# A change to a kernel

A Trainium2 kernel in raw Bass. Each change is traced through the code before it is run; then its result is given, and at the end why.

## The inputs

The reference program's inputs, by name, type and shape:

~~~text
L0_attn_x: float32 [1, 8192, 512]
L0_attn_W_qkv: float32 [512, 1536]
L0_attn_b_qkv: float32 [1536]
L0_attn_W_out: float32 [512, 512]
L0_attn_b_out: float32 [512]
L0_ffn_w_gate: int32 [1536, 512]
L0_ffn_w_up: int32 [1536, 512]
L0_ffn_w_down: int32 [512, 1536]
L0_c: float32 [1, 512]
L0_wmod: float32 [512, 3072]
~~~

## The kernel

This version passes the check below. Parts that the changes do not touch are left out, as marked.

~~~python
from collections import namedtuple
from contextlib import ExitStack
import numpy as np
import concourse.bass as bass
from concourse import mybir
F32 = mybir.dt.float32
F32R = mybir.dt.float32r
I32 = mybir.dt.int32
ALU = mybir.AluOpType
ACT = mybir.ActivationFunctionType
AX = mybir.AxisListType
P = 128
L = 8192
D = 512
HID = 1536
E = 32
C = D // P
HB = HID // P
HPC = P // E
GT = 4
GN = GT * P
NG = L // GN
UNITS = 3 * C
FT = 2 * GT
FG = L // (FT * P)
# ... lines 26 to 32 left out
B11, B21, T1, T4, T2, B22, T3 = range(7)
# ... lines 34 to 36 left out
Signals = namedtuple("Signals", "wide_ready wd_in xt_ps xf_ready a_ready y_gated y_ready y_out xr_ready state_ready ktok_ready op_ready pj_ready part_out b_ready sum_made b_high")
# ... lines 38 to 43 left out
def groups(eng, first, last, body, begin=0):
    for g in range(begin, first):
        body(g, g % 2)
    with eng.Fori(first // 2, last // 2) as pair:
        for parity in range(2):
            body(pair * 2 + parity, parity)
    for g in range(last, NG):
        body(g, g % 2)
def build(nc, x, w_qkv, b_qkv, b_cols, w_out, b_out, c_vec, c_row, w_mod, w_mod_t, ffn_words, out):
    top = ExitStack()
    with top:
        def sem(name):
            return top.enter_context(nc.semaphore(name))
# ... lines 57 to 60 left out
        x_mid = nc.dram_tensor("x_mid", (L, D), F32, kind="Internal").ap()
        gb_dram = nc.dram_tensor("gb_dram", (1, D), F32, kind="Internal").ap()
        downs = nc.dram_tensor("downs", (HB, P, D), F32, kind="Internal").ap()
        parts = nc.dram_tensor("parts", (HB, P, 8, 2, P), F32, kind="Internal").ap()
# ... lines 65 to 76 left out
        w_hi = sbuf(top, "w_hi", [P, C, 4 * D], F32R)
        w_lo = sbuf(top, "w_lo", [P, C, 4 * D], F32R)
# ... lines 79 to 111 left out
        norm = (xg, stats, mean_var, var_eps, rstd, sem("x_in"), sem("ln_chain"), sem("var_ready"),
                sem("rstd_ready"), sem("xn_ready"))
        attn, att, shared = attention(nc, top, sem, sbuf, psum, ident, gb_dram, mod_col, half_neg, w_hi, w_lo, xt_hi, xt_lo,
# ... lines 115 to 117 left out
        ffn = feed_forward(sem, later, ident, mod_col, half_neg, norm, gb_dram, parts, att, shared, x_mid, out)
        block = top.enter_context(nc.Block())
        @block.sync
        def _(sp):
            first_loads, groups_after = ffn.sync(sp)
            attn.sync(sp, first_loads)
            groups_after()
        @block.gpsimd
        def _(pool):
            low, groups_after = ffn.gpsimd(pool)
            groups_after(attn.gpsimd(pool, low))
        @block.scalar
        def _(act):
            high, groups_after = ffn.scalar(act)
            attn.scalar(act, high)
            groups_after()
        @block.vector
        def _(dve):
            sum_of, low, groups_after = ffn.vector(dve)
            groups_after(attn.vector(dve, sum_of, low))
        @block.tensor
        def _(pe):
            last_group, last_projection = attn.tensor(pe)
# ... lines 141 to 151 stand in the diff
    WQ, WK, WV, WO = 0, D, 2 * D, 3 * D
    xg, stats, mean_var, var_eps, rstd, x_in, ln_chain, var_ready, rstd_ready, xn_ready = norm
    z_exp = sbuf(s, "z_exp", [P, 2, GN])
    z_relu = sbuf(s, "z_relu", [P, 2, GN])
    kt, qt, v, r_den, probs, prod, prod_hi, prod_lo, k_sum, a_hi, a_lo = turned
    xf = sbuf(s, "xf", [P, 2, GN])
    k_past = sbuf(s, "k_past", [P, C])
    kv_diag = sbuf(s, "kv_diag", [P, C, P])
# ... lines 160 to 167 left out
    pj = psum(s, "pj", [P, 2, 512])
    sc = psum(s, "sc", [P, HPC, 512])
    num = psum(s, "num", [P, 512])
    state = psum(s, "state", [P, 512])
    y_bank, turn_bank, den_bank, x_bank = (sc[:, i, :] for i in range(HPC))
    init_done, dve_passed = sem("init_done"), sem("dve_passed")
    xr_in, y_out = [sem(f"xr_in{i}") for i in range(2)], [sem(f"y_out{i}") for i in range(2)]
    c_in, qkb_in, bv_in, w_in, wt_in = (sem("c_in"), sem("qkb_in"), sem("bv_in"), [sem(f"w_in{i}") for i in range(4)],
# ... lines 176 to 179 left out
    qk_hi, qk_lo, v_hi, v_lo, o_hi, o_lo = (sem("qk_hi"), sem("qk_lo"), sem("v_hi"), sem("v_lo"), sem("o_hi"), sem("o_lo"))
# ... lines 181 to 197 left out
    num_ready, a_ready, a_hi_ready, a_lo_ready = sem("num_ready"), sem("a_ready"), sem("a_hi_ready"), sem("a_lo_ready")
    kt_ps, ktok_ready, state_ready, kv_ready = sem("kt_ps"), sem("ktok_ready"), sem("state_ready"), sem("kv_ready")
# ... lines 200 to 206 left out
    high = [w[:, k, n * D:(n + 1) * D] for w, ks in ((w_hi, range(C)), (w_lo, range(2))) for k in ks for n in range(2)]
    high += [w_lo[:, 0, 3 * D:], w_lo[:, 1, 3 * D:]]
# ... lines 209 to 212 left out
    blocks = [columns(w_hi, 2 * D), columns(w_lo, 2 * D),
              [w_lo[:, 2 + b // 8, b % 8 * P:(b % 8 + 1) * P] for b in range(16)], columns(w_hi, 3 * D)]
    filled = [w_hi[:, :, 2 * D:3 * D], w_lo[:, :, 2 * D:3 * D], w_lo[:, 2:4, 0:2 * D], w_hi[:, :, 3 * D:]]
    flat_diag = kv_diag[:, :, :].rearrange("p c f -> p (c f)")
    shared = Shared([xg[:, t, :] for t in range(GT)] + [z[:, i, :] for z in (z_exp, z_relu) for i in range(2)],
# ... lines 218 to 224 left out
                    [num[:, :], sc[:, 0, :], sc[:, 1, :], state[:, :]])
    raw_qk = [buf[:, :, :].rearrange("p c n -> p (c n)").rearrange("p (k n) -> p k n", k=2) for buf in (kt[1], qt[1])]
# ... lines 227 to 247 left out
        bank = odd_bank(tile, t) if c % 2 else num
# ... lines 249 to 251 left out
    def sync(sp, first_loads):
# ... lines 253 to 265 left out
        def load_units(g, parity):
            wait(sp, a_ready, g * GT)
# ... lines 268 to 293 left out
        for i in range(2):
            sp.dma_start(raw_qk[i], w_qkv[2 * i * P:2 * (i + 1) * P, 0:2 * D].rearrange("(k p) n -> p k n", p=P)).then_inc(w_in[i], 16)
        sp.dma_start(qk_bias[:, :, :].rearrange("p a c -> p (a c)"), b_cols[:, 0:2 * C]).then_inc(qkb_in, 16)
        sp.dma_start(raw_v[:, :, :], w_qkv[:, WV:WV + D].rearrange("(k p) n -> p k n", p=P)).then_inc(w_in[2], 16)
        sp.dma_start(bv_row[:, :], b_qkv[2 * D:3 * D].rearrange("(a n) -> a n", a=1).broadcast_to([P, D])).then_inc(bv_in, 16)
# ... lines 299 to 303 left out
        sp.wait_ge(qk_lo, 2)
        load_rows(0, GA_MOD)
        sp.wait_ge(qk_lo, 4)
# ... lines 307 to 345 left out
    def gpsimd(pool, low):
        def rstd_of(g):
            wait(pool, var_ready, g + 1)
# ... lines 349 to 355 left out
        def prod_low(g, c):
            wait(pool, prod_hi_ready, g * C + c + 1)
            pool.tensor_tensor(out=prod_lo[:, :], in0=prod[:, :], in1=prod_hi[:, :].bitcast(F32),
                               op=ALU.subtract).then_inc(prod_lo_ready, 1)
        def a_low(tile):
            wait(pool, a_hi_ready, tile + 1)
            pool.tensor_tensor(out=a_lo[:, :], in0=a_t[:, :], in1=a_hi[:, :].bitcast(F32),
                               op=ALU.subtract).then_inc(a_lo_ready, 1)
# ... lines 364 to 372 left out
        def make_parts(g, parity, k):
# ... lines 374 to 377 left out
            pool.tensor_tensor(out=a21, in0=a11, in1=a21, op=ALU.subtract).then_inc(unit_made, 1)
            wait(pool, unit_made, made + 1)
            pool.tensor_tensor(out=a11, in0=a22, in1=a11, op=ALU.subtract).then_inc(unit_made, 1)
            wait(pool, unit_made, made + 3)
            pool.tensor_tensor(out=a12, in0=a12, in1=a11, op=ALU.subtract).then_inc(unit_made, 1)
# ... lines 383 to 390 left out
        def low_part(raw_w, at, hi_done, lo_done, k):
            pool.wait_ge(hi_done, k + 1)
            pool.tensor_tensor(out=w_lo[:, k, at:at + D], in0=raw_w[:, k, :], in1=w_hi[:, k, at:at + D].bitcast(F32),
                               op=ALU.subtract).then_inc(lo_done, 1)
# ... lines 395 to 430 left out
        pool.tensor_tensor(out=gabo_row[:, :], in0=gabo_row[:, :], in1=ga_row[:, :], op=ALU.mult).then_inc(ga_ready, 1)
        pool.wait_ge(ga_ready, 2)
        def group(g, parity):
            ahead = not isinstance(g, int) or g + 1 < NG
            two_ahead = not isinstance(g, int) or g + 2 <= NG
            n = g + 1
# ... lines 437 to 442 stand in the diff
            if ahead:
                q_times_sum(n, other, 0)
            if ahead:
                prod_low(n, 0)
            last_bias(g, 1)
            if two_ahead or last:
                rstd_of(g + 2)
            if ahead:
                q_times_sum(n, other, 1)
            last_residual(g, 1)
            if not last:
# ... lines 454 to 463 stand in the diff
            if ahead:
                q_times_sum(n, other, 2)
            last_residual(g, 2)
            if ahead:
                prod_low(n, 2)
            if not last:
# ... lines 470 to 477 left out
            if not last:
# ... lines 479 to 486 left out
    def scalar(act, high):
# ... lines 488 to 508 left out
        def exp_relu(g, n):
            kind, c = unit_of(n)
            bias, scale = qk_bias[:, 1 - kind, c:c + 1], (1.0, Q_SCALE)[kind]
            wait(act, pj_ready, g * UNITS + n + 1)
            wait(act, phi_ready, g * 2 * C + n - 1)
            act.activation(z_exp[:, n % 2, :], pj[:, n % 2, :], ACT.Relu, bias=qk_neg[:, 1 - kind, c:c + 1],
                           scale=-scale).then_inc(below_ready, 1)
            act.activation(z_relu[:, n % 2, :], pj[:, n % 2, :], ACT.Relu, bias=bias, scale=scale).then_inc(relu_ready, 1)
            wait(act, below_ready, g * 2 * C + n + 1)
            act.activation(z_exp[:, n % 2, :], z_exp[:, n % 2, :], ACT.Exp, scale=-1.0).then_inc(exp_ready, 1)
# ... lines 519 to 525 left out
        def k_rows(tile):
            wait(act, kt_ps, tile + 1)
            wait(act, state_ready, tile)
            act.activation(k_tok[:, :], turn_bank_of(tile), ACT.Copy).then_inc(ktok_ready, 1)
        def state_out(tile):
            wait(act, state_ready, tile + 1)
            act.activation(kv_diag[:, :, :].rearrange("p c f -> p (c f)"), state[:, :], ACT.Copy).then_inc(kv_ready, 1)
        def a_high(tile):
            wait(act, a_ready, tile + 1)
            wait(act, op_ready, tile)
            act.activation(a_hi[:, :], a_t[:, :], ACT.Copy).then_inc(a_hi_ready, 1)
# ... lines 537 to 544 left out
        def high_part(raw_w, i, at, hi_done, k):
            act.wait_ge(w_in[i], 16)
            act.activation(w_hi[:, k, at:at + D], raw_w[:, k, :], ACT.Copy).then_inc(hi_done, 1)
# ... lines 548 to 551 left out
        for k in range(C):
            act.wait_ge(w_in[k // 2], 16)
            act.activation(w_hi[:, k, 0:2 * D], raw_qk[k // 2][:, k % 2, :], ACT.Copy).then_inc(qk_hi, 1)
# ... lines 555 to 561 left out
        exp_relu(0, 0)
        exp_relu(0, 1)
        exp_relu(0, 2)
        prod_high(0, 0)
        exp_relu(0, 3)
        high_part(raw_o, 3, WO, o_hi, 0)
        exp_relu(0, 4)
        high_part(raw_o, 3, WO, o_hi, 1)
        exp_relu(0, 5)
# ... lines 571 to 574 left out
        exp_relu(0, 6)
# ... lines 576 to 578 left out
        exp_relu(0, 7)
# ... lines 580 to 592 left out
        def group(g, parity):
            ahead = not isinstance(g, int) or g + 1 < NG
            two_ahead = not isinstance(g, int) or g + 2 <= NG
            n = g + 1
            other = 1 - parity
            last = isinstance(g, int) and g == NG - 1
            if ahead:
# ... lines 600 to 613 stand in the diff
                exp_relu(n, 4)
                den_out(n, other, 0, den_bank)
            k_rows(g * GT + 1)
            if ahead:
                prod_high(n, 1)
            a_high(g * GT + 1)
# ... lines 620 to 622 left out
            if ahead:
                exp_relu(n, 5)
            state_out(g * GT + 1)
            if ahead:
                exp_relu(n, 6)
# ... lines 628 to 630 left out
                exp_relu(n, 7)
# ... lines 632 to 636 left out
            if last:
                evacuate(NG + 1, 0, sc[:, 1, :])
                evacuate(NG + 1, 1, sc[:, 3, :])
            a_high(g * GT + 2)
# ... lines 641 to 645 left out
            state_out(g * GT + 2)
# ... lines 647 to 654 left out
            if not last:
                k_rows(g * GT + 3)
            if last:
# ... lines 658 to 663 left out
            a_high(g * GT + 3)
# ... lines 665 to 671 left out
            if not last:
                state_out(g * GT + 3)
        groups(act, 2, NG - 2, group)
    def vector(dve, sum_of, low):
# ... lines 676 to 681 left out
        def norm_var(g):
# ... lines 683 to 690 left out
            dve.tensor_scalar(var_eps[:, 0:GT], mean_var[:, 0:GT, 1], EPS_LN, None, ALU.add).then_inc(var_ready, 1)
        def norm_x(g, tiles=range(GT)):
            wait(dve, rstd_ready, g + 1)
            for t in tiles:
                ins = dve.tensor_scalar(xg[:, t, :], xg[:, t, :], mean_var[:, t, 0:1], rstd[:, t:t + 1],
                                        ALU.subtract, ALU.mult)
            if tiles[-1] == GT - 1:
                ins.then_inc(xn_ready, 1)
        def a_low(tile):
            dve.wait_ge(a_hi_ready, tile + 1)
            dve.tensor_tensor(out=a_lo[:, :], in0=a_t[:, :], in1=a_hi[:, :].bitcast(F32),
                              op=ALU.subtract).then_inc(a_lo_ready, 1)
        def xt_low(g, parity, c):
            if isinstance(g, int) and g == NG:
                return
            wait(dve, xt_hi_done, g * C + c + 1)
            dve.tensor_tensor(out=xt_lo[parity][:, c, :], in0=xf[:, c % 2, :],
                              in1=xt_hi[parity][:, c, :].bitcast(F32), op=ALU.subtract).then_inc(xt_lo_done, 1)
# ... lines 709 to 724 left out
        def v_rows(g, parity, t):
            wait(dve, pj_ready, g * UNITS + 2 * C + t + 1)
            dve.tensor_tensor(out=v[parity][:, t, :], in0=pj[:, t % 2, :], in1=bv_row[:, :],
                              op=ALU.add).then_inc(v_ready, 1)
        def recip(g, parity, c):
            wait(dve, den_ready, g * C + c + 1)
            dve.reciprocal(r_den[parity][:, c, :], r_den[parity][:, c, :]).then_inc(rden_ready, 1)
# ... lines 732 to 738 left out
        def divide(tile, g, parity, t):
# ... lines 740 to 747 left out
            ins.then_inc(a_ready, 1)
        def gate_y(tile):
            wait(dve, op_ready, tile + 1)
            if isinstance(tile, int) and tile == 0:
                dve.wait_ge(ga_ready, 2)
            wait(dve, y_ready, tile)
            dve.tensor_tensor(out=y[:, :], in0=y_bank_of(tile), in1=ga_row[:, :],
                              op=ALU.mult).then_inc(y_gated, 1)
        def gate_last(g, t):
            tile = g * GT + t - 1
            if not isinstance(tile, int) or tile >= 0:
                gate_y(tile)
# ... lines 760 to 789 left out
        dve.memset(most_of_all[:, :], 0.0).then_inc(most_merged, 1)
        dve.memset(kv_diag[:, :, :], 0.0).then_inc(init_done, 1)
        norm_stats(0)
        norm_var(0)
        dve.wait_ge(c_ready, 1)
        modulation_column(0, wt_sa, SA)
# ... lines 796 to 801 stand in the diff
        dve.wait_ge(const_done, 2)
        dve.wait_ge(c_ready, 2)
# ... lines 804 to 814 stand in the diff
        dve.sem_inc(col_ready, 1)
        feature(0, 0, 2)
        modulation_column(3, wt_cb, CB)
        dve.tensor_scalar(mod_col[:, CB, :], mod_col[:, CB, :], 1.0, None, ALU.add).then_inc(col_ready, 1)
        feature(0, 0, 3)
        norm_stats(1)
        norm_var(1)
        feature(0, 0, 4)
# ... lines 823 to 841 stand in the diff
            two_ahead = not isinstance(g, int) or g + 2 <= NG
            n = g + 1
            other = 1 - parity
            last = isinstance(g, int) and g == NG - 1
            checked = isinstance(g, int) and g == NG - 2
            if checked:
                dve.wait_ge(most_merged, 3 * HB + 1)
                dve.tensor_scalar(beyond[:, :], most_of_all[:, :], EXACT, None, ALU.is_gt).then_inc(beyond_ready, 1)
            if not isinstance(g, int) or g > 0:
                v_rows(g, parity, 3)
# ... lines 852 to 857 stand in the diff
                norm_stats(NG + 1, range(2))
            gate_last(g, 0)
            divide(g * GT, g, parity, 0)
            if last:
                norm_stats(NG + 1, range(2, 3))
                a_low(g * GT)
# ... lines 864 to 884 left out
            if last:
# ... lines 886 to 891 left out
            if ahead:
                feature(n, other, 5)
                recip(n, other, 0)
                feature(n, other, 6)
            gate_last(g, 2)
            if last:
                sum_of(0, T1, 0)
            divide(g * GT + 2, g, parity, 2)
            if last:
                sum_of(0, T2, 0)
                a_low(g * GT + 2)
            if two_ahead:
                xt_low(g + 2, parity, 0)
# ... lines 905 to 908 left out
            if two_ahead:
                xt_low(g + 2, parity, 1)
            if ahead:
                v_rows(n, other, 0)
            mask(g * GT + 3)
            if ahead:
                recip(n, other, 1)
                v_rows(n, other, 1)
            near_last = isinstance(g, int) and g == NG - 2
            if near_last:
                recip(n, other, 2)
            gate_last(g, 3)
            if last:
                low(0, T1, 0)
# ... lines 923 to 925 left out
            if two_ahead:
                xt_low(g + 2, parity, 2)
            if ahead:
                v_rows(n, other, 2)
            if two_ahead:
                xt_low(g + 2, parity, 3)
            if ahead:
                recip(n, other, 3 if near_last else 2)
            if last:
# ... lines 935 to 937 left out
        def last_tile():
            gate_y(NG * GT - 1)
        return last_tile
    def tensor(pe):
# ... lines 942 to 953 left out
        def project(g, parity, u):
# ... lines 955 to 966 left out
            for i, (hi_w, hi_x, k) in enumerate(passes):
                if i == 2 * C and u == UNITS - 1 and not (isinstance(g, int) and g == 0):
                    wait(pe, a_ready, g * GT)
# ... lines 970 to 973 left out
                w = w_hi if hi_w else w_lo
                xt = (xt_hi if hi_x else xt_lo)[parity]
                if first and hi_w and hi_x:
                    pe.wait_ge(qk_hi, k + 1)
# ... lines 978 to 980 left out
                elif first:
                    pe.wait_ge(qk_lo, k + 1)
# ... lines 983 to 993 left out
            pe.matmul(bank, head_ones[:, c % 2, :], prod_hi[:, :], start=True, stop=False)
            pe.matmul(bank, head_ones[:, c % 2, :], prod_lo[:, :], start=False, stop=True).then_inc(den_ps, 1)
        def scores(tile, g, parity, t):
            if t == 0:
                wait(pe, phi_ready, (g + 1) * 2 * C)
# ... lines 999 to 1005 stand in the diff
            if not isinstance(g, int) or g + 2 <= NG:
                wait(pe, xf_ready, (g + 2) * C + (0, 0, 0, 2)[t])
            else:
                wait(pe, xf_ready, (NG + 1) * C + (0, 0, 0, 2)[t])
            cols = slice(t * P, (t + 1) * P)
# ... lines 1011 to 1016 left out
        def k_turn(tile, parity, t):
            if isinstance(tile, int) and tile >= (NG - 1) * GT:
                pe.wait_ge(v_ready, NG * C)
                pe.wait_ge(a_ready, tile)
# ... lines 1021 to 1025 left out
        def numerators(tile, g, parity, t):
            wait(pe, kv_ready, tile)
            wait(pe, a_ready, tile)
            if isinstance(tile, int) and (NG - 1) * GT <= tile < NG * GT - 1:
                pe.wait_ge(ktok_ready, tile + 1)
# ... lines 1031 to 1036 left out
            for c in range(C):
                for h in range(HPC):
                    rows = slice(h * E, (h + 1) * E)
                    pe.matmul(num_part(tile, t, c, h), kv_diag[rows, c, rows], qt[parity][rows, c, t * P:(t + 1) * P],
                              start=(c < 2), stop=False, skip_group_check=True)
            wait(pe, v_ready, g * C + t + 1)
            wait(pe, probs_ready, (tile + 1) * HPC)
            for c in range(C):
                for h in range(HPC):
                    f = c * P + h * E
                    mm = pe.matmul(num_part(tile, t, c, h), v[parity][:, t, f:f + E],
                                   probs[:, h, c * P:(c + 1) * P], start=False, stop=(c >= 2),
                                   skip_group_check=True)
            mm.then_inc(num_ready, 1)
        def add_state(tile, parity, t):
            wait(pe, ktok_ready, tile + 1)
            for c in range(C):
                for h in range(HPC):
                    f = slice(c * P + h * E, c * P + (h + 1) * E)
                    mm = pe.matmul(state[h * E:(h + 1) * E, f], k_tok[:, f], v[parity][:, t, f],
                                   start=False, stop=False, skip_group_check=True)
            mm.then_inc(state_ready, 1)
        def out_project(tile):
# ... lines 1060 to 1064 left out
            passes = [(a, w, c) for a, w in ((a_hi, w_hi), (a_hi, w_lo), (a_lo, w_hi)) for c in range(C)]
# ... lines 1066 to 1068 left out
            mm.then_inc(op_ready, 1)
        def gate_products(i):
            pe.wait_ge(wm_late_in[i], 16)
            pe.wait_ge(xf_ready, C)
            pe.wait_ge(c_bc_ready, 1)
            for k in range(C):
# ... lines 1075 to 1091 stand in the diff
                denominators(0, (u - 5) // 2, num[:, :])
            if u == 8:
                x_turn(1, 0, sc[:, 2, :])
                x_turn(1, 1, sc[:, 3, :])
            if u == 10:
                pe.wait_ge(ga_copied, 1)
# ... lines 1098 to 1157 left out
        front(2, 0, 0)
        for g in range(2, NG - 2):
            group(g, g % 2)
            front(g + 1, (g + 1) % 2, 0)
        rest(NG - 2, 0, 0)
        for t in range(1, GT - 1):
# ... lines 1164 to 1173 stand in the diff
        return last_group, last_projection
    signals = Signals(wide_ready, wd_in, xt_ps, xf_ready, a_ready, y_gated, y_ready, y_out, xr_ready, state_ready, ktok_ready, op_ready,
                      pj_ready, part_out + made_out, b_ready, sum_made, b_high)
    return Programs(sync, gpsimd, scalar, vector, tensor), signals, shared
def feed_forward(sem, later, ident, mod_col, half_neg, norm, gb_dram, parts, att, shared, x_mid, out):
    stats, mean_var, var_eps, rstd = norm[1:5]
# ... lines 1180 to 1182 left out
    b_ready, b_high, sum_made = att.b_ready, att.b_high, att.sum_made
    x_in, xr_in, y_out = sem("fx_in"), [sem(f"fxr_in{i}") for i in range(4)], [sem(f"fy_out{i}") for i in range(4)]
    ring_in = [sem(f"ring_in{i}") for i in range(4)]
    ln_chain, var_ready, rstd_ready, xn_ready = (sem("fln_chain"), sem("fvar_ready"), sem("frstd_ready"),
# ... lines 1187 to 1197 left out
    last_read = {B11: p4_ps, B21: p4_ps, T1: p6_ps, T2: p6_ps, B22: p7_ps, T3: p7_ps, T4: p4_ps}
    sum_order = (T1, T2, T3, T4)
    high_order = [(op, 0) for op in (T1, T2, B22, T3, B11, B21, T4)] + [(op, 1) for op in (B11, B21, T1, T2, B22, T3, T4)]
    first_high_order = [(op, k) for op in (B11, B21) for k in range(2)]
# ... lines 1202 to 1209 left out
    def operand(G, op, k):
        if isinstance(G, int) and G == 0:
            return full[{B11: T1, B21: T4}.get(op, op)][k]
        return {B11: xf[0], B21: xf[2], B22: xf[3]}.get(op, full[op][k]) if k == 0 else full[op][k]
    def wait_turned(eng, G, k, which):
        if isinstance(G, int) and G == 0:
            eng.wait_ge(att.xf_ready, (NG + 1) * C + (0, 0, 2 * k + 1, 2 * k + 2)[which])
# ... lines 1217 to 1223 left out
    def each_group(eng, body):
        body(0)
        with eng.Fori(1, FG - 1) as G:
            body(G)
        body(FG - 1)
    def sync(sp):
        def load_parts(G, q):
            wait(sp, p4_ps, G * HB + (q - 3))
            to = filled[q % 4].bitcast(F32)
            sp.dma_start(to, parts[q % HB, :, :, :, :].rearrange("p o k n -> p (o k n)")
                         .rearrange("p (r n) -> p r n", r=(4, 4, 2, 4)[q % 4])).then_inc(ring_in[q % 4], 16)
        def load_x(G):
            if isinstance(G, int) and G == 1:
                sp.wait_ge(att.xt_ps, (NG + 2) * C)
# ... lines 1238 to 1261 left out
        def first_loads(slots):
            for signal in att.part_out:
# ... lines 1264 to 1266 left out
        def body(G):
            last = isinstance(G, int) and G == FG - 1
            if isinstance(G, int) and G == 0:
                load_x(1)
            for half in range(2):
                for q in range(half * 6, half * 6 + 6):
                    if not last or q + 4 < HB:
                        load_parts(G, q + 4)
                if last and half:
                    for t in range(4):
                        load_late(t)
                    for t in range(FT):
                        store_late(t)
                        if t < 4:
                            load_late(t + 4)
                    continue
                for t in range(FT):
                    i = half * FT + t
                    store(G, i)
                    if not last or i + 3 < FT:
                        load_residual(G, i + 3)
                    if i == FT + 2 and (not isinstance(G, int) or G + 2 < FG):
                        load_x(G + 2)
        def groups_after():
            sp.wait_ge(att.op_ready, NG * GT)
            load_parts(0, 3)
            sp.wait_ge(att.y_gated, NG * GT)
            sp.dma_start(gb_row[:, :], gb_dram.broadcast_to([P, D])).then_inc(gb_in, 16)
            for slot in range(2):
                sp.wait_ge(att.y_out[slot], 16 * NG * GT // 2)
            for i in range(3):
                load_residual(0, i)
            body(0)
            with sp.Fori(1, FG - 2) as G:
                body(G)
            body(FG - 2)
            body(FG - 1)
            for slot in range(4):
                sp.wait_ge(y_out[slot], 16 * FG * 4)
        return first_loads, groups_after
    def gpsimd(pool):
        def low(G, op, k):
            wait(pool, b_high, high_count(G, op, k))
            pool.tensor_tensor(out=b_lo[op][k], in0=operand(G, op, k), in1=b_hi[op][k].bitcast(F32),
                               op=ALU.subtract).then_inc(b_ready[op], 1)
        def rstd_of(G):
            wait(pool, var_ready, G)
            pool.tensor_tensor(out=rstd[:, :], in0=var_eps[:, :], in1=half_neg[:, :], op=ALU.pow).then_inc(rstd_ready, 1)
        def h_low(G, q, i):
            wait(pool, h_hi_ready, G * (2 * HB) + (2 * q + 2 - i))
            b = q % 6 * 2 + i
            pool.tensor_tensor(out=h_lo[b], in0=h[i], in1=h_hi[b].bitcast(F32), op=ALU.subtract).then_inc(h_lo_ready, 1)
# ... lines 1319 to 1326 left out
        def body(G):
            ahead = not isinstance(G, int) or G + 1 < FG
            for q in range(HB):
                if q not in (5, 11):
                    h_low(G, q, 1)
                    h_low(G, q, 0)
                if q == 5:
                    h_low(G, q, 1)
                    h_low(G, q, 0)
                    if ahead:
                        rstd_of(G + 1)
                    for i in range(FT):
                        residual(G, i)
            h_low(G, 11, 1)
            h_low(G, 11, 0)
            if ahead:
                for i in range(FT, 2 * FT):
                    residual(G, i)
            else:
                for t in range(FT - 1):
                    late_residual(t)
        def groups_after(last_tiles):
            pool.wait_ge(b_ready[T3], 2)
            last_tiles()
            each_group(pool, body)
        return low, groups_after
    def scalar(act):
        def high(G, op, k):
            if isinstance(G, int) and G == 0:
                act.wait_ge(att.pj_ready, NG * UNITS)
# ... lines 1357 to 1359 left out
            else:
                wait_turned(act, G, k, {B11: 0, B21: 1, B22: 3}[op])
            act.activation(b_hi[op][k], operand(G, op, k), ACT.Copy).then_inc(b_high, 1)
        def evacuate(G, i, bank):
# ... lines 1364 to 1366 left out
            if k == 0:
                wait(act, b_ready[B21], G * 2)
# ... lines 1369 to 1373 left out
            to = xf[(0, 2, 1, 3)[which]] if k == 0 else (full[B11][1], full[B21][1], xf[1], full[B22][1])[which]
# ... lines 1375 to 1392 left out
        def silu2(G, q):
            wait(act, c12_ready, G * HB + (q + 1))
            wait(act, h2_ready, G * HB + q)
            if isinstance(G, int) and G == 0 and q == 0:
                act.wait_ge(att.xr_ready, NG * GT)
# ... lines 1398 to 1402 left out
        def step(G, q, extra):
            save_p1(G, q)
            save_p5(G, q)
            silu1(G, q)
            h_high(G, q - 1, 1)
            save_u2(G, q)
            h_high(G, q - 1, 0)
            extra()
            silu2(G, q)
        def nothing():
            pass
        def body(G):
            ahead = not isinstance(G, int) or G + 1 < FG
            save_u2(G, 0)
            silu2(G, 0)
            for q in range(1, 6):
                step(G, q, nothing)
            h_high(G, 5, 1)
            h_high(G, 5, 0)
            save_p1(G, 6)
            save_p5(G, 6)
            silu1(G, 6)
            save_u2(G, 6)
            silu2(G, 6)
            for q in range(7, HB):
                step(G, q, (lambda i=q - 9: evacuate(G + 1, i, dn[i])) if ahead and q >= 9 else nothing)
            if not ahead:
                h_high(G, 11, 1)
                h_high(G, 11, 0)
                return
            evacuate(G + 1, 3, dn[3])
            for op in (T1, T2, B22, T3):
                high(G + 1, op, 0)
            h_high(G, 11, 1)
            high(G + 1, B11, 0)
            high(G + 1, B21, 0)
            h_high(G, 11, 0)
            high(G + 1, T4, 0)
            for i, bank in ((4, sums[0]), (5, sums[1]), (6, xs[0]), (7, xs[1])):
                evacuate(G + 1, i, bank)
            for op in (B11, B21, T1, T2, B22, T3, T4):
                high(G + 1, op, 1)
            save_p1(G + 1, 0)
            save_p5(G + 1, 0)
            silu1(G + 1, 0)
        def groups_after():
            save_p1(0, 0)
            high(0, T2, 1)
            silu1(0, 0)
            act.wait_ge(att.op_ready, NG * GT)
            high(0, T3, 0)
            high(0, T3, 1)
            save_p5(0, 0)
            high(0, T4, 0)
            high(0, T4, 1)
            each_group(act, body)
        return high, groups_after
    def vector(dve):
        def sum_of(G, op, k):
            a, b, c, d = xf if k == 0 else (full[B11][1], xf[1], full[B21][1], full[B22][1])
# ... lines 1463 to 1466 left out
            if isinstance(G, int) and G == 0 and op in (T1, T4):
                dve.wait_ge(b_ready[B11 if op == T1 else B21], k + 1)
# ... lines 1469 to 1471 left out
            dve.tensor_tensor(out=full[op][k], in0=in0, in1=in1, op=ALU.subtract).then_inc(sum_made, 1)
        def low(G, op, k):
            wait(dve, b_high, high_count(G, op, k))
            dve.tensor_tensor(out=b_lo[op][k], in0=operand(G, op, k), in1=b_hi[op][k].bitcast(F32),
                              op=ALU.subtract).then_inc(b_ready[op], 1)
# ... lines 1477 to 1481 left out
        def norm_var(G):
# ... lines 1483 to 1489 left out
            dve.tensor_scalar(var_eps[:, :], mean_var[:, :, 1], EPS_LN, None, ALU.add).then_inc(var_ready, 1)
        def norm_x(G, pair):
            wait(dve, rstd_ready, G)
            for t in (2 * pair, 2 * pair + 1):
                ins = dve.tensor_scalar(xg[t], xg[t], mean_var[:, t, 0:1], rstd[:, t:t + 1], ALU.subtract, ALU.mult)
# ... lines 1495 to 1514 left out
        def times_gate2(G, q):
# ... lines 1516 to 1518 left out
            if isinstance(G, int) and G == 0 and q == 0:
                dve.wait_ge(att.y_ready, NG * GT)
            dve.tensor_tensor(out=h[1], in0=c22, in1=gate[1], op=ALU.mult).then_inc(h2_ready, 1)
        def gate_y(G, i):
            if isinstance(G, int) and G == 0 and i == 0:
                dve.wait_ge(gb_done, 1)
            wait(dve, dn_ps, G * 16 + (i + 1))
            wait(dve, y_ready, G * 16 + (i - 1))
            dve.tensor_tensor(out=y[i % 2], in0=dn[i % 4], in1=gb_row[:, :], op=ALU.mult).then_inc(y_gated, 1)
        sign, size = xf[2], xf[3]
        def clamp_sizes():
            dve.wait_ge(gb_in, 16)
            dve.tensor_scalar(sign, gb_row[:, :], 0.0, 2.0, ALU.is_ge, ALU.mult)
            dve.scalar_tensor_tensor(size, gb_row[:, :], -1.0, gb_row[:, :], ALU.mult, ALU.max).then_inc(gb_chain, 1)
        def clamp_signs():
            dve.wait_ge(gb_chain, 1)
            dve.tensor_scalar(size, size, 0.25, None, ALU.max).then_inc(gb_chain, 1)
            dve.wait_ge(gb_chain, 2)
            dve.scalar_tensor_tensor(gb_row[:, :], sign, -1.0, size, ALU.add, ALU.mult).then_inc(gb_chain, 1)
# ... lines 1538 to 1555 stand in the diff
                    norm_var(G + 1)
                if ahead and 7 <= q < 10:
                    norm_x(G + 1, q - 6)
# ... lines 1559 to 1565 stand in the diff
            for i in range(FT - 1):
                gate_y(G, i)
            add_c11(G, 6)
            gate_y(G, FT - 1)
            add_c12(G, 6)
# ... lines 1571 to 1577 stand in the diff
                times_gate1(G, 11)
                for i in range(FT, 2 * FT):
                    gate_y(G, i)
                dve.wait_ge(y_gated, FG * 16)
                dve.wait_ge(xr_in[3], FG * 64)
                dve.tensor_tensor(out=xg[FT - 1], in0=y[1], in1=xg[FT - 1], op=ALU.add).then_inc(last_ready, 1)
# ... lines 1584 to 1589 left out
            low(G + 1, T1, 0)
            times_gate1(G, 11)
            sum_of(G + 1, T4, 0)
            for op in (T2, B22, T3, B11, B21, T4):
                low(G + 1, op, 0)
            sum_of(G + 1, T1, 1)
            gate_y(G, FT)
            sum_of(G + 1, T2, 1)
            sum_of(G + 1, T3, 1)
# ... lines 1599 to 1606 stand in the diff
            gate_y(G, FT + 3)
            low(G + 1, T3, 1)
            low(G + 1, T4, 1)
            for i in range(FT + 4, FT + 6):
                gate_y(G, i)
            add_c11(G + 1, 0)
            for i in range(FT + 6, FT + 8):
                gate_y(G, i)
        def groups_after(last_tile):
            add_c11(0, 0)
            low(0, T1, 1)
            sum_of(0, T4, 0)
            sum_of(0, T4, 1)
            low(0, T2, 0)
            low(0, T2, 1)
            sum_of(0, T3, 1)
            low(0, B22, 0)
            low(0, B22, 1)
            low(0, T3, 0)
            low(0, T3, 1)
# ... lines 1627 to 1634 stand in the diff
            return ap if exact else ap.bitcast(F32)
        def product(G, q, pairs, bank, start):
            for op in {op: a for a, op in pairs}:
                if q == 0:
                    wait(pe, b_ready[op], G * 2 + 2)
            passes = [(a, op, part, k) for a, op in pairs for part in (b_hi, b_lo) for k in range(2)]
            for i, (a, op, part, k) in enumerate(passes):
                mm = pe.matmul(bank, as_(blocks[q % 4][2 * a + k]), as_(part[op][k]), start=(start and i == 0),
                               stop=(i == len(passes) - 1), skip_group_check=True)
            return mm
        def either(winograd, plain):
            return winograd if exact else plain
        def p1(G, q):
            wait(pe, ring_in[q % 4], G * 48 + 16 * (q // 4 + 1))
            wait(pe, h1_ready, G * HB + (q - 1))
            if isinstance(G, int) and G == 0 and q == 1:
                pe.wait_ge(att.xf_ready, (NG + 2) * C)
# ... lines 1652 to 1658 stand in the diff
            if isinstance(G, int) and G == 0 and q == 0:
                pe.wait_ge(att.y_gated, NG * GT - 1)
            wait(pe, c12_ready, G * HB + q)
            product(G, q, either([(S1, T1)], [(A21, T1), (A21, B11)]), sums[1], True).then_inc(p5_ps, 1)
        def p6(G, q):
            wait(pe, c11_ready, G * HB + (q + 1))
            product(G, q, either([(S2, T2)], [(A11, T1), (A11, B11)]), xs[q % 2], not exact).then_inc(p6_ps, 1)
# ... lines 1666 to 1671 left out
        def p4(G, q):
            wait(pe, c22_ready, G * HB + (q + 1))
            product(G, q, either([(A22, T4)], [(A21, B11), (A22, B21)]), xs[q % 2], not exact).then_inc(p4_ps, 1)
        def down(G, i, blocks_of):
            half, t = divmod(i, FT)
            if blocks_of[0] == 0:
                wait(pe, y_gated, G * 16 + (i - 3))
                if isinstance(G, int) and G == 0 and i < 4:
                    pe.wait_ge(att.y_gated, NG * GT)
                    pe.wait_ge(att.xf_ready, (NG + 2) * C)
            for j in blocks_of:
                if t == 0:
                    wait(pe, h_lo_ready, G * (2 * HB) + 2 * (half * 6 + j + 1))
                    if isinstance(G, int) and G == 0:
                        pe.wait_ge(att.wd_in[(half * 6 + j) // C], 16 * C)
                rows = slice(t % GT * P, (t % GT + 1) * P)
                for part in (h_hi, h_lo):
                    mm = pe.matmul(dn[i % 4], as_(part[j * 2 + t // GT][:, rows]), as_(wd[half * 6 + j]),
                                   start=(j == 0 and part is h_hi), stop=(j == 5 and part is h_lo), skip_group_check=True)
# ... lines 1691 to 1699 left out
        def step(G, q):
            if isinstance(G, int) and G == 0 and q == 1:
                p2(G, q)
                p7(G, q - 1)
            else:
                p1(G, q)
                p7(G, q - 1)
                p2(G, q)
            p5(G, q)
            p4(G, q - 1)
            p6(G, q)
            p3(G, q)
        def body(G):
# ... lines 1713 to 1715 left out
            for half in range(2):
# ... lines 1717 to 1720 left out
                for q in range(first + 1, first + 6):
                    step(G, q)
# ... lines 1723 to 1752 left out
                if not half:
                    p1(G, 6)
                    p2(G, 6)
                    p5(G, 6)
                elif ahead:
                    p1(G + 1, 0)
# ... lines 1759 to 1770 stand in the diff
_TURNED = ("L0_c",)
def word_blocks(w_gate, w_up, w_down):
    w_gate, w_up = (np.asarray(w).reshape(HB, P, C, P).transpose(0, 2, 3, 1) for w in (w_gate, w_up))
    units = [np.concatenate([w_gate[j, k], w_gate[j, k + 2], w_up[j, k + 2], w_up[j, k]], axis=1)
             for j in range(HB) for k in range(2)]
    return np.concatenate([np.stack(units), np.asarray(w_down).T.reshape(HB, P, D)])
# ... lines 1777 to 1805 left out
~~~

## The check

Each version is built for the chip and then run in the instruction-level simulator with its race detector on. The run must end, and the outputs must be finite and agree with the reference within bounds. A version can fail by a data race, a semaphore race, a deadlock, NaN or inf, wrong values, a read of memory that it has not written, or a refusal by the build. The simulator fills memory that was never written with NaN and refuses most reads of bytes that still belong to an earlier tile. The race detector takes semaphore waits and drains, with what follows from them, as order. Queue order serves between TensorE's matmuls and transposes, except in the row-tile case below; on another engine it does not order a compute instruction's write after an earlier compute instruction's read, whatever the distance. It also counts as data races, when nothing orders them, two engines on one PSUM bank and 32-partition quadrant, reads included; two matmuls from different row tiles of one tiling mode into one bank and quadrant; and two Pool instructions in which different Q7 cores both read or both write the same 16 partitions, the cores being counted from each operand's start partition. A wait on an engine's compute instruction covers its earlier compute instructions. Most reads of SBUF or PSUM bytes last written under another tensor's name are refused, padding included.

## Change 1, to the kernel above

~~~diff
--- before.py
+++ after.py
@@ -141,11 +141,13 @@
             pe.wait_ge(att.wide_ready, 1)
             flag = pe.value_load(wide[0:1, 0:1])
             with pe.If(flag < 1):
-                last_group()
-                ffn.tensor(pe, True, last_projection)
+                first_product, groups_after = ffn.tensor(pe, True, last_projection)
+                last_group(first_product)
+                groups_after()
             with pe.Else():
-                last_group()
-                ffn.tensor(pe, False, last_projection)
+                first_product, groups_after = ffn.tensor(pe, False, last_projection)
+                last_group(first_product)
+                groups_after()
 def attention(nc, s, sem, sbuf, psum, ident, gb_dram, mod_col, half_neg, w_hi, w_lo, xt_hi, xt_lo, ga_row,
               gabo_row, bv_row, qk_bias, qk_neg, causal, head_ones, c_col, norm, turned, later, wide, x, w_qkv, b_qkv,
               b_cols, w_out, b_out, c_vec, c_row, w_mod, w_mod_t, ffn_words, x_mid, parts, downs):
@@ -437,6 +439,10 @@
             other = 1 - parity
             last = isinstance(g, int) and g == NG - 1
             last_bias(g, 0)
+            if last:
+                for op in (B11, B21):
+                    for k in range(2):
+                        low(0, op, k)
             last_residual(g, 0)
             if not last:
                 a_low(g * GT)
@@ -454,10 +460,6 @@
                 a_low(g * GT + 1)
             if ahead:
                 prod_low(n, 1)
-            if last:
-                for op in (B11, B21):
-                    for k in range(2):
-                        low(0, op, k)
             last_bias(g, 2)
             if not isinstance(g, int):
                 make_parts(g, parity, 0)
@@ -600,14 +602,14 @@
                 exp_relu(n, 0)
                 exp_relu(n, 1)
             k_rows(g * GT)
-            a_high(g * GT)
-            if ahead:
-                exp_relu(n, 2)
-            state_out(g * GT)
             if last:
                 for op in (B11, B21):
                     for k in range(2):
                         high(0, op, k)
+            a_high(g * GT)
+            if ahead:
+                exp_relu(n, 2)
+            state_out(g * GT)
             if ahead:
                 prod_high(n, 0)
                 exp_relu(n, 3)
@@ -796,6 +798,11 @@
         norm_x(0)
         modulation_column(1, wt_ca, CA)
         dve.tensor_scalar(mod_col[:, CA, :], mod_col[:, CA, :], 1.0, None, ALU.add).then_inc(mod_ready, 1)
+        for k in range(C):
+            dve.wait_ge(qk_hi, k + 1)
+            dve.tensor_tensor(out=w_lo[:, k, 0:2 * D], in0=raw_qk[k // 2][:, k % 2, :],
+                              in1=w_hi[:, k, 0:2 * D].bitcast(F32), op=ALU.subtract).then_inc(qk_lo, 1)
+            xt_low(0, 0, k)
         dve.wait_ge(qkb_in, 16)
         link(dve.tensor_scalar(qk_bias[:, 0, :], qk_bias[:, 0, :], Q_SCALE, None, ALU.mult))
         dve.tensor_scalar(qk_neg[:, :, :], qk_bias[:, :, :], -1.0, None, ALU.mult).then_inc(bias_ready, 1)
@@ -804,11 +811,6 @@
         for k in range(C):
             ins = dve.tensor_scalar(c_bc[:, k, :], causal[:, :], 0.0, c_col[:, k:k + 1], ALU.mult, ALU.add)
         ins.then_inc(c_bc_ready, 1)
-        for k in range(C):
-            dve.wait_ge(qk_hi, k + 1)
-            dve.tensor_tensor(out=w_lo[:, k, 0:2 * D], in0=raw_qk[k // 2][:, k % 2, :],
-                              in1=w_hi[:, k, 0:2 * D].bitcast(F32), op=ALU.subtract).then_inc(qk_lo, 1)
-            xt_low(0, 0, k)
         feature(0, 0, 0)
         feature(0, 0, 1)
         modulation_column(2, wt_sb, SB)
@@ -823,19 +825,18 @@
         feature(0, 0, 5)
         norm_x(1)
         feature(0, 0, 6)
+        dve.wait_ge(bv_in, 16)
+        v_rows(0, 0, 0)
         recip(0, 0, 0)
         feature(0, 0, 7)
-        dve.wait_ge(bv_in, 16)
-        v_rows(0, 0, 0)
-        recip(0, 0, 1)
         v_rows(0, 0, 1)
         xt_low(1, 1, 0)
         xt_low(1, 1, 1)
+        recip(0, 0, 1)
         v_rows(0, 0, 2)
-        recip(0, 0, 2)
-        v_rows(0, 0, 3)
         xt_low(1, 1, 2)
         xt_low(1, 1, 3)
+        v_rows(0, 0, 3)
         dve.wait_ge(gb_saved, 16)
         def group(g, parity):
             ahead = not isinstance(g, int) or g + 1 < NG
@@ -852,6 +853,8 @@
             mask(g * GT)
             if ahead:
                 feature(n, other, 0)
+            if isinstance(g, int) and g == 0:
+                recip(0, 0, 2)
             if not last:
                 recip(g, parity, 3)
             if last:
@@ -999,7 +1002,7 @@
             wait(pe, y_gated, min(tile - 1, (NG - 1) * GT - 1) if isinstance(tile, int) else tile - 1)
             wait(pe, a_ready, min(tile, (NG - 1) * GT) if isinstance(tile, int) else tile)
             wait(pe, ktok_ready, tile)
-            if not isinstance(g, int) or g + 1 < NG:
+            if (not isinstance(g, int) or g + 1 < NG) and not (isinstance(g, int) and g == 0 and t < 2):
                 wait(pe, den_ready, (g + 1) * C + (0, 0, 1, 2)[t])
             if isinstance(tile, int) and tile == (NG - 2) * GT + 1:
                 pe.wait_ge(wide_ready, 1)
@@ -1075,17 +1078,22 @@
                 mm = pe.matmul(late_bank[i], c_bc[:, k, :], wm_late[i][:, k, :],
                                start=(k == 0), stop=(k == C - 1))
             mm.then_inc(late_mm, 1)
+        def clear_state():
+            pe.matmul(state[:, :], kv_diag[:, 0, :], kv_diag[:, :, :].rearrange("p c f -> p (c f)"),
+                      start=True, stop=False, skip_group_check=True)
         pe.wait_ge(const_done, 1)
+        pe.wait_ge(init_done, 1)
+        pe.wait_ge(var_ready, 1)
+        for i in range(5):
+            clear_state()
         for c in range(C):
             x_turn(0, c, sc[:, c, :])
+        for i in range(6):
+            clear_state()
         for u in range(UNITS):
             if u == 2 * C:
                 pe.wait_ge(v_lo, C)
             project(0, 0, u)
-            if u == 2:
-                pe.wait_ge(init_done, 1)
-                pe.matmul(state[:, :], kv_diag[:, 0, :], kv_diag[:, :, :].rearrange("p c f -> p (c f)"),
-                          start=True, stop=False, skip_group_check=True)
             if u in (5, 7):
                 gate_products((u - 5) // 2)
             if u in (5, 7, 9, 11):
@@ -1164,10 +1172,13 @@
             front(NG - 2, 0, t)
             rest(NG - 2, 0, t)
         front(NG - 2, 0, GT - 1)
-        def last_group():
+        def last_group(first_product):
             rest(NG - 2, 0, GT - 1)
             for t in range(GT):
                 front(NG - 1, 1, t)
+                if t == GT - 1:
+                    pe.wait_ge(a_ready, NG * GT - 1)
+                    first_product()
                 rest(NG - 1, 1, t)
         def last_projection():
             out_project(NG * GT - 1)
@@ -1538,18 +1549,20 @@
         def clamp_scales():
             dve.wait_ge(gb_chain, 3)
             dve.tensor_scalar(gb_row[:, :], gb_row[:, :], W_SCALE, W_SCALE, ALU.mult, ALU.mult).then_inc(gb_done, 1)
-        def step(G, q, extra):
+        def step(G, q, extra, last_tile):
             add_c22(G, q - 1)
+            if isinstance(G, int) and G == 0 and q == 1:
+                last_tile()
             add_c11(G, q)
             times_gate2(G, q - 1)
             times_gate1(G, q - 1)
             extra()
             add_c12(G, q)
-        def body(G):
+        def body(G, last_tile):
             ahead = not isinstance(G, int) or G + 1 < FG
             def aside(q):
-                if isinstance(G, int) and G == 0 and q < 4:
-                    (clamp_sizes, clamp_signs, clamp_scales)[q - 1]()
+                if isinstance(G, int) and G == 0 and 2 <= q < 5:
+                    (clamp_sizes, clamp_signs, clamp_scales)[q - 2]()
                 if ahead and 2 <= q < 6:
                     norm_stats(G + 1, q - 2)
                 if ahead and q == 5:
@@ -1559,7 +1572,7 @@
             if not isinstance(G, int) or G > 0:
                 add_c12(G, 0)
             for q in range(1, 6):
-                step(G, q, lambda: aside(q))
+                step(G, q, lambda: aside(q), last_tile)
             add_c22(G, 5)
             times_gate2(G, 5)
             times_gate1(G, 5)
@@ -1571,7 +1584,7 @@
             if ahead:
                 norm_x(G + 1, 0)
             for q in range(7, HB):
-                step(G, q, lambda: aside(q))
+                step(G, q, lambda: aside(q), last_tile)
             if not ahead:
                 add_c22(G, 11)
                 times_gate2(G, 11)
@@ -1599,8 +1612,8 @@
             gate_y(G, FT + 1)
             sum_of(G + 1, T4, 1)
             low(G + 1, B11, 1)
+            gate_y(G, FT + 2)
             low(G + 1, B21, 1)
-            gate_y(G, FT + 2)
             low(G + 1, T1, 1)
             low(G + 1, T2, 1)
             low(G + 1, B22, 1)
@@ -1627,8 +1640,7 @@
             add_c12(0, 0)
             low(0, T4, 0)
             low(0, T4, 1)
-            last_tile()
-            each_group(dve, body)
+            each_group(dve, lambda G: body(G, last_tile))
         return sum_of, low, groups_after
     def tensor(pe, exact, last_projection):
         def as_(ap):
@@ -1652,7 +1664,7 @@
             product(G, q, [(A11, B11)], xs[q % 2], True).then_inc(p1_ps, 1)
         def p2(G, q):
             if isinstance(G, int) and G == 0 and q == 0:
-                pe.wait_ge(att.ktok_ready, NG * GT - 1)
+                pe.wait_ge(ring_in[0], 16)
             wait(pe, c11_ready, G * HB + q)
             product(G, q, [(A12, B21)], sums[0], True).then_inc(p2_ps, 1)
         def p5(G, q):
@@ -1759,12 +1771,15 @@
                     p2(G + 1, 0)
                     p5(G + 1, 0)
                 down(G, i + FT - 1, range(6))
-        p1(0, 0)
-        p2(0, 0)
-        p1(0, 1)
-        last_projection()
-        p5(0, 0)
-        each_group(pe, body)
+        def first_product():
+            p2(0, 0)
+        def groups_after():
+            p1(0, 0)
+            p1(0, 1)
+            last_projection()
+            p5(0, 0)
+            each_group(pe, body)
+        return first_product, groups_after
     return Programs(sync, gpsimd, scalar, vector, tensor)
 _INS = ["L0_attn_x", "L0_attn_W_qkv", "L0_attn_b_qkv", "L0_attn_W_out", "L0_attn_b_out",
         "L0_c", "L0_wmod"]
~~~

### Trace

1. The hunks in order.
   - PE driver: `ffn.tensor` now returns `first_product, groups_after`, and `last_group` takes the product.
   - Pool: `low(0, B11/B21, k)` moves ahead of `last_residual(NG-1, 0)` (b_lo, b_ready).
   - ACT: `high(0, B11/B21, k)` moves ahead of `a_high` and `state_out` of tile (NG-1)*GT (b_hi, b_high).
   - DVE start: the `w_lo`/`xt_low(0,0,k)` loop moves ahead of the bias work.
   - DVE: `v_rows`, `recip` and `xt_low(1,1,·)` are reordered, and `recip(0,0,2)` moves into group 0.
   - PE `scores`: the `den_ready` wait is dropped for g=0, t<2.
   - PE start: eleven `clear_state` matmuls on bank `state` replace the one at u==2.
   - `last_group`: `p2(0,0)` runs before `rest(NG-1,1,3)`, behind `a_ready >= NG*GT-1`.
   - FFN DVE: `last_tile` moves into step q==1 and the clamps to q=2..4; `gate_y(G,FT+2)` precedes `low(G+1,B21,1)`.
   - `p2`: the wait `ktok_ready >= NG*GT-1` becomes `ring_in[0] >= 16`.

2. `clear_state` reads `kv_diag`, written by `dve.memset(kv_diag[:, :, :], 0.0).then_inc(init_done, 1)`. PE now waits `init_done >= 1` before the first clear. `var_ready` reaches 1 at `norm_var(0)`, which follows that memset in DVE order and needs nothing from PE in the printed lines. The output is 512 fp32, one bank. Each start clears the bits and writes zero times zero, so repeating it changes nothing. Does anything use the bank between the new place and u==2? `x_turn(0,c)` writes `sc` and `project` uses `pj`; `gate_products` comes at u=5 and 7, after the old clear too. `state` stays zero with its bits set for `add_state`, whose matmuls use start=False.

3. DVE start. The moved loop waits `qk_hi` (ACT copies of loaded weights) and `xt_hi_done`. The turned x needs `norm_x(0)` and the SA and CA columns, and `mod_ready` is incremented directly above the loop. Could ACT wait for `bias_ready` before writing xt_hi? Lines 555 to 561 are left out; the printed `exp_relu` is what uses the bias. SP's `qk_lo` waits are met earlier, so its loads only move forward.

4. `v_rows(0,0,0)` now precedes `feature(0,0,7)`. It needs `pj_ready >= 9`, that is unit 8. Unit 8 reuses `pj[0]`, last read in `exp_relu(0,6)`, which waits `phi_ready >= 5`; features 0..4 are already issued. `exp_relu(0,7)` needs 6, features 0..5. Denominators at u=7 need c=1 only. No cycle arises. `xt_low(1,1,2)` and `(1,1,3)` now precede `v_rows(0,0,3)`: the turns that feed them sit in left-out lines, and nothing printed makes them wait for `v_ready` 4.

5. `scores` for tiles 0 and 1 loses `den_ready >= 4`. In steady state the wait protects `den_bank = sc[:, 2]` from scores. For group 0 the printed call is `denominators(0, (u - 5) // 2, num[:, :])`, so the sums are in `num`, and `scores` into `sc` cannot hit them. Could `numerators(0)` overwrite `num` while ACT's `den_out(0,3)` still reads it? Its first matmuls (`start=(c < 2)`) come before the printed `probs_ready` wait. A remaining order is `xf_ready >= 2*C` in `scores`: a wait on ACT's evacuation covers ACT's earlier instructions. Whether `den_out(0,3)` precedes the evacuation of (1,3), or lines 1031 to 1036 wait themselves, is left out. This remains the least closed spot.
   The moved `recip(0,0,2)` precedes `recip(g, parity, 3)`, so `rden_ready` still counts in order, and both precede `divide(0)`.

6. ACT `high` in the last group now follows `k_rows((NG-1)*GT)`, hence `kt_ps >= (NG-1)*GT+1`. That turn waited `v_ready >= NG*C`, so `pj_ready >= NG*UNITS` is already met. It also waited `a_ready >= (NG-1)*GT`, and it follows `rest(NG-2,0,3)` on PE. Readers of group NG-2's buffers are therefore finished even without the `state_out` wait. Pool's `low` waits `b_high` 1..4, which ACT supplies without needing `last_residual(NG-1,0)`: scores for that tile need `y_gated >= (NG-1)*GT-1`, and the residual behind that gate was issued in group NG-2. No circular wait appears.

7. Early `p2(0,0)` writes `sums[0]`. Is the deleted ktok wait still served? `numerators` on tile NG*GT-2 does `pe.wait_ge(ktok_ready, tile + 1)`, exactly NG*GT-1, and it sits in `rest(NG-1,1,2)`, earlier on PE. Divides of tile NG*GT-2 are covered by the new `a_ready >= NG*GT-1`, which formerly came from `numerators(NG*GT-1)`.
   Does the last tile use that bank? The old p2 ran after its numerators without waiting for its divide, `a_ready` NG*GT, so a shared bank would already have raced there. Can it be a scores bank? `k_turn` in the last group waits `v_ready`, which points to a `pj` bank for the turn that p2 guarded, not `sc`.
   Weights: `ring_in[0] >= 16` is now explicit, where `p1(0,0)` used to supply it. Operand: `product` waits `b_ready[B21] >= 2`, supplied by the earlier Pool lows. `c11_ready >= 0` is trivial.

8. `last_tile` now follows `add_c22(0,0)`. PE order is p1(0,0), p1(0,1), last_projection, p5(0,0), then the body. `p5(0,0)` needs `y_gated >= NG*GT-1`, met by `gate_last(NG-1,3)`, not by the last tile. `p2(0,1)` needs `c11_ready >= 1`, and DVE adds c11(0,0) before the body. `p7(0,0)` precedes any `down`, and only `down` waits `y_gated >= NG*GT`. `times_gate2(0,0)` waits `att.y_ready >= NG*GT`, but `last_tile` stands before it in step 1, and Pool's `last_tiles` only needs `b_ready[T3] >= 2` first. SP loads `gb_row` after `y_gated >= NG*GT`; `clamp_sizes` moved to q=2, after the gate. Had it stayed at q=1 it would still follow. No hang.
   Does the y bank survive the delay? `p2(0,1)`, `p5(0,1)` and `p6(0,0)` had no wait on the last gate before either; `down` into `dn` has it.

9. The clamps end at q=4, and `gate_y(0,0)` waits `gb_done` after q=6. `sign` and `size` are overwritten by evacuations from q>=9 only.

10. `gate_y(G,FT+2)` needs `down(G,FT+2)`. On PE the printed tail puts `p2(G+1,0)`, which needs `low(G+1,B21,1)`, just before `down(G, i+FT-1)`. A down with index FT+6 itself waits `y_gated >= G*16+FT+3`, which is this gate, so gating earlier helps and forms no cycle.

11. Build side: the lambda passes `last_tile` into `body`, and its test uses `isinstance(G, int)`, so symbolic G skips it. Both If branches call the same structure. No allocation grows.

12. The riskiest new access is p2's write to `sums[0]` ahead of the last rest. It is closed by `pe.wait_ge(a_ready, NG * GT - 1)` with the ktok wait in `numerators`. The residual doubt is `num` at tile 0 (step 5), which would be a data race if left-out lines do not order it. The forecast is a pass.

Verdict before the run: it passes the check (chance of passing: 76 in 100).

### Result

The version passed the check.

## Why change 1 passed

A near version failed with a data race:

~~~text
PsumBankConflict: PSUM bank conflict (core 0): PE WRITE(pj) and the earlier DVE READ(pj) both use PSUM bank 0, partitions 0-31, and nothing orders them: the earlier instruction is DVE instruction #1258 and engine PE is only synchronized with DVE instructions through #1254.
Prior Instruction I-4964 : DVE TensorTensor out=[dt.float32@a_t_set+128:[[512, 128], [256, 2], [1, 128]]] in=[dt.float32@pj_set+128:[[1024, 128], [256, 2], [1, 128]], dt.float32@r_den1_set+768:[[2048, 128], [1024, 2], [1, 128]]] op=AluOpType.mult  update:S[a_ready]++1
[cut]
~~~

From that version to this one:

~~~diff
--- before.py
+++ after.py
@@ -1178,5 +1178,5 @@
                 front(NG - 1, 1, t)
                 if t == GT - 1:
-                    pe.wait_ge(ktok_ready, NG * GT - 1)
+                    pe.wait_ge(a_ready, NG * GT - 1)
                     first_product()
                 rest(NG - 1, 1, t)
~~~

The riskiest spot is `first_product()`, which runs `p2(0,0)` ahead of `rest(NG - 1, 1, GT - 1)`. Before the change p2 followed `numerators` of tile NG*GT-1, whose `wait(pe, a_ready, tile)` demands NG*GT-1. Moving p2 forward leaves that wait behind; the new `pe.wait_ge(a_ready, NG * GT - 1)` restores it.

The near version waited there on `ktok_ready` instead. `numerators` of tile NG*GT-2 already asks for that count with `pe.wait_ge(ktok_ready, tile + 1)`, and `ktok_ready` comes from ACT's `k_rows`, which waits `kt_ps` and `state_ready` and, for tile NG*GT-2, stands before `a_high`'s wait for that tile's `a_ready`, so it does not cover DVE's divide of that tile.

The message's DVE instruction reads `pj_set+128` with `r_den1_set+768`. Since 768 = 512 + 256, that is c=1 (with c=3), t=2, parity 1: likely the divide of tile NG*GT-2 = 62 (NG = 16, GT = 4). It ends in `update:S[a_ready]++1`, the increment that brings `a_ready` to 63, exactly the value now awaited. The `PE WRITE(pj)` is likely p2's write to `sums[0]`; the message does not name it.

The deciding rule, two engines on one PSUM bank and partition quadrant must be ordered, comes from the check and the message. The Trainium skill's PSUM page says the chip raises an error there and colliding reads mostly return wrong data (this kernel: not run on a chip).

The trace in hindsight. The forecast was right. Step 7 decided it: it named `a_ready >= NG*GT-1` as the cover for the divide of tile NG*GT-2 and saw that it formerly came from `numerators(NG*GT-1)`.

Step 8's "only `down` waits `y_gated >= NG*GT`" holds for the printed TensorE waits it is about; `sp.wait_ge(att.y_gated, NG * GT)` waits for it too, as the same step says. Step 9 is false in "after q=6": `gate_y` for i < FT-1 stands before `add_c11(G, 6)`, after the q=5 work.

Step 7's guess of a `pj` bank is supported by the message. Its placing of `numerators` in `rest` and step 5's account of what orders `num` rested on left-out lines. The pass settles step 5's open doubt about tile 0 for the simulator.

To carry over. When a matmul is moved ahead of other work on its engine, list the waits in the work it overtakes, and check that the replacement wait covers the last reader of the bank it writes, for instance by being on the semaphore incremented by that reader, at that reader's count.
